# A change to a kernel

A Trainium2 kernel in Tile for eight cores. Each change is traced through the code before it is run; then its result is given, and at the end why.

## The inputs

From the reference program:

~~~python
kernel_name = 'mk_pixart_seq_d1_seqx_r2_deb1ea'
~~~

The reference program's inputs, by name, type and shape, before any split over the cores:

~~~text
x: bfloat16 [16, 512, 512]
ctx_1024: bfloat16 [16, 120, 512]
cond_1024: bfloat16 [16, 512]
L0_xcond_Wq: bfloat16 [512, 512]
L0_xcond_bq: bfloat16 [512]
L0_xcond_Wkv: bfloat16 [512, 1024]
L0_xcond_bkv: bfloat16 [1024]
L0_xcond_Wp: bfloat16 [512, 512]
L0_xcond_bp: bfloat16 [512]
L0_xcond_Wss_q: bfloat16 [512, 1024]
L0_xcond_bss_q: bfloat16 [1024]
L0_xcond_Wss_kv: bfloat16 [512, 1024]
L0_xcond_bss_kv: bfloat16 [1024]
~~~

## The kernel

This version passes the check below.

~~~python
import math
from concourse import act_sets, mybir
from concourse.masks import make_identity
from concourse.replica_groups import get_cc_xor_peer_info
BF = mybir.dt.bfloat16
F32 = mybir.dt.float32
ET = mybir.EngineType
AF = mybir.ActivationFunctionType
OP = mybir.AluOpType
AX = mybir.AxisListType
I32 = mybir.dt.int32
LIMIT = 1e25
WARM = 18
P = 128
NB = 2
S = 120
GROUPS = [list(range(8))]
W8 = ("core_a", "core_b", "hbm")
TANH_SET = [s.name for s in act_sets.SETS].index("exp_and_others")
LNEXP_SET = [s.name for s in act_sets.SETS].index("natural_log_exp_and_others")
def input_shard_spec():
    return {
        "x": (W8, None, None),
        "ctx_1024": (W8, None, None),
        "L0_xcond_Wss_q": (None, W8),
        "L0_xcond_bss_q": (W8,),
        "L0_xcond_Wss_kv": (None, W8),
        "L0_xcond_bss_kv": (W8,),
    }
class Plan:
    def __init__(self, bufs):
        self.bufs = bufs
        self.tasks = {}
    def add(self, name, engs, fn, deps=(), at=0.0, slot=None, uses=(), due=None):
        assert name not in self.tasks, name
        self.tasks[name] = dict(engs=engs, fn=fn, deps=list(deps) + [n.split(".")[0] for n in uses], at=at, slot=slot, uses=list(uses), due=due)
    def after(self, name, *others):
        self.tasks[name]["deps"] += others
    def run(self, free):
        done = set()
        for item in ORDER.split():
            name, eng = item.split(":")
            task = self.tasks[name]
            assert eng in task["engs"] and done.issuperset(task["deps"]), item
            task["fn"](eng)
            done.add(name)
        assert len(done) == len(self.tasks), set(self.tasks) - done
ORDER = """
ct:p th:a lnset:a sct:v ss:p w0:p ssm:v w1:p pre:p w2:p bn00:v w3:p bnc0:a xch:g late:q w4:p w5:p w6:p bn01:v
w7:p w8:p w9:p rs00:a w10:p w11:p rsc0:a w12:p xn00:v w13:p rs01:a w14:p xnc0:v xt00:p bnc1:v ctp0:p modt:p
bias:p mod:v biasv:v w15:p cm0a:v w16:p cm0b:a w17:p xm0a:v xm0b:a xn01:v kp0:p bn11:v rsc1:a xt10:p ke0:a
qp00:p bn10:v xnc1:v rs1:a vp0:p qe00:v xm10:a xn11:v xn10:v ctp1:p ve0:v s0:p cm1:a xt20:p bn20:v qp10:p
bn21:v xb2:g e0:a xt21:p qe10:v vp1:p xb1:g xm21:v kp1:p bn31:v rs2:a xb4:g xm20:a ve1:v pd0:p s1:p ke1:v
xn20:g r0:a po0:p xn21:v qp20:p bn30:v e1:a ot0:v qp21:p xb7:g qe20:v xt31:p xb5:g qe21:v rs3:a po1:p xm31:v
pd1:p s2:p xb0:g xn30:v xt30:p e2:a y0:p xm30:v xn31:g qp31:p yt0:v r1:a s3:p qe31:v qp30:p xb3:g e3:a ot1:v
xt41:p xb6:g qe30:v pd2:p po2:p xm41:v xt40:p r2:a s4:p xm40:v y1:p e4:a ot2:v pd3:p yt1:v qp41:p r3:a y2:p
qe41:v s5:p yt2:v pd4:p e5:a po3:p qp40:p ot3:v y3:p qe40:v r4:a s6:p yt3:v po4:p e6:a ot4:v pd5:p y4:p r5:a
s7:p yt4:v po5:p e7:a pd6:p ot5:v y5:p r6:a po6:p yt5:v pd7:p h0:p r7:a ot6:v y6:p po7:p yt6:v h1:p ot7:v
fine:v total:p flag:v y71:p y70:p yt71:v yt70:v
"""
def kernel(tc, ins, outs):
    nc = tc.nc
    out = outs[0]
    x, ctx, cond = ins["x"], ins["ctx_1024"], ins["cond_1024"]
    Wq, bq = ins["L0_xcond_Wq"], ins["L0_xcond_bq"]
    Wkv, bkv = ins["L0_xcond_Wkv"], ins["L0_xcond_bkv"]
    Wp, bp = ins["L0_xcond_Wp"], ins["L0_xcond_bp"]
    Wsq, bsq = ins["L0_xcond_Wss_q"], ins["L0_xcond_bss_q"]
    Wsk, bsk = ins["L0_xcond_Wss_kv"], ins["L0_xcond_bss_kv"]
    isq = 1.0 / math.sqrt(32.0)
    def act_set(i):
        nc.scalar.add_instruction(mybir.InstLoadActFuncSet(name=nc.get_next_instruction_name(), act_func_set_id=i, ins=[], outs=[]))
    with (
        tc.sbuf_pool(name="w", bufs=1) as wp,
        tc.sbuf_pool(name="wk", bufs=3) as wk,
        tc.sbuf_pool(name="wf", bufs=1) as wf,
        tc.psum_pool(name="ps", bufs=2) as ps,
        tc.psum_pool(name="pso", bufs=1) as pso,
        tc.psum_pool(name="pss", bufs=1) as pss,
        tc.manual_schedule(engines={ET.PE, ET.DVE, ET.Activation, ET.Pool, ET.SP}),
    ):
        act_set(TANH_SET)
        idn = wp.tile([P, P], BF, name="idn")
        make_identity(nc, idn[:])
        eps = wp.tile([P, 1], F32, name="eps")
        nc.vector.memset(eps[:], 1e-5)
        heat = wp.tile([P, 512], BF, name="heat")
        nc.vector.memset(heat[:], 0.0)
        ones = wp.tile([S, 32], BF, name="ones")
        nc.vector.memset(ones[:], 1.0)
        ones_f = wp.tile([P, 16], F32, name="ones_f")
        nc.vector.memset(ones_f[:], 1.0)
        c_sb = wp.tile([16, 512], BF, name="c_sb")
        nc.sync.dma_start(out=c_sb[:], in_=cond[:, :])
        wss = wp.tile([P, 2, 4, P], BF, name="wss")
        nc.sync.dma_start(out=wss[:, 0, :, :], in_=Wsq.rearrange("(p k) f -> p k f", k=4))
        nc.sync.dma_start(out=wss[:, 1, :, :], in_=Wsk.rearrange("(p k) f -> p k f", k=4))
        x_sb = [[wp.tile([P, 2, 512], BF, name=f"x_sb{b}{h}") for h in range(2)] for b in range(NB)]
        def load_x(b, h):
            nc.sync.dma_start(out=x_sb[b][h][:], in_=x[b].rearrange("(p j) c -> p j c", j=4)[:, 2 * h:2 * h + 2, :])
        load_x(0, 0)
        bss = wp.tile([16, 256], BF, name="bss")
        nc.gpsimd.dma_start(out=bss[:, 0:128], in_=bsq[:].partition_broadcast(16))
        nc.gpsimd.dma_start(out=bss[:, 128:256], in_=bsk[:].partition_broadcast(16))
        ctx_sb = wp.tile([S, NB, 512], BF, name="ctx_sb")
        nc.sync.dma_start(out=ctx_sb[:], in_=ctx.rearrange("b s c -> s b c"))
        wkv = wp.tile([P, 4, 1024], BF, name="wkv")
        nc.sync.dma_start(out=wkv[:, :, 0:512], in_=Wkv.rearrange("(k p) f -> p k f", p=P)[:, :, 0:512])
        bqk = wp.tile([8, P], BF, name="bqk")
        nc.sync.dma_start(out=bqk[0:4, :], in_=bq.rearrange("(m p) -> m p", p=P))
        nc.sync.dma_start(out=bqk[4:8, :], in_=bkv[0:512].rearrange("(m p) -> m p", p=P))
        wq = wp.tile([P, 4, 512], BF, name="wq")
        bv_bc = wp.tile([S, 512], BF, name="bv_bc")
        wpj = wp.tile([P, 4, 512], BF, name="wpj")
        bp_bc = wp.tile([P, 512], BF, name="bp_bc")
        def late_loads(e):
            for k in range(2):
                nc.sync.dma_start(out=wq[:, 2 * k:2 * k + 2, :], in_=Wq.rearrange("(k p) f -> p k f", p=P)[:, 2 * k:2 * k + 2, :])
            load_x(0, 1)
            nc.sync.dma_start(out=wkv[:, :, 512:1024], in_=Wkv.rearrange("(k p) f -> p k f", p=P)[:, :, 512:1024])
            nc.sync.dma_start(out=bv_bc[:], in_=bkv[512:1024].partition_broadcast(S))
            load_x(1, 0)
            load_x(1, 1)
            for k in range(4):
                nc.sync.dma_start(out=wpj[:, k, :], in_=Wp.rearrange("(k p) f -> p k f", p=P)[:, k, :])
            nc.sync.dma_start(out=bp_bc[:], in_=bp[:].partition_broadcast(P))
        AT = dict(c=10.8, wss=11.7, x00=12.7, bss=12.6, ctx=13.4, wk=15.0, bqk=15.2, wq=17.0, x01=17.9, wv=19.5, bv=19.9, x10=20.7, x11=21.5, wp=23.1, bp=23.5)
        th = wp.tile([P, 4, 16], F32, name="th")
        sct = wp.tile([P, 4, 16], BF, name="sct")
        ssm = wp.tile([16, 256], BF, name="ssm")
        ssr = wp.tile([16, NB, P], BF, name="ssr")
        mod = wp.tile([P, NB, 16], F32, name="mod")
        bqk_sb = wp.tile([P, 8], F32, name="bqk_sb")
        ev = [wp.tile([P, 8, 512], BF, name=f"ev{u}") for u in range(8)]
        cn = wp.tile([S, NB, 512], BF, name="cn")
        cT = wp.tile([P, 4, NB, S], BF, name="cT")
        kT = wp.tile([P, 4, NB, S], BF, name="kT")
        v_sb = [wp.tile([S, 512], BF, name=f"v_sb{b}") for b in range(NB)]
        hT = [wp.tile([P, 4, 512], BF, name=f"hT{b}") for b in range(NB)]
        qT = [wp.tile([P, 4, 512], BF, name=f"qT{b}") for b in range(NB)]
        guard = wp.tile([P, 2, 8], F32, name="guard")
        nc.vector.memset(guard[:], 0.0)
        nmc = wp.tile([S, 1], F32, name="nmc")
        sqc = wp.tile([S, 1], F32, name="sqc")
        stc = wp.tile([S, 6], F32, name="stc")
        mvc = wp.tile([S, 2], F32, name="mvc")
        lvc = wp.tile([S, NB], F32, name="lvc")
        rsc = wp.tile([S, NB], F32, name="rsc")
        T = {}
        plan = Plan({"g": 2, "o": 1, "d": 1, "s": 1})
        add = plan.add
        def bank(tag, shape, dt, name):
            return (ps if tag == "g" else pso).tile(shape, dt, name=name, tag=tag)
        for w in range(WARM):
            def f(e, w=w):
                if w == 0:
                    T["heat"] = bank("d", [P, 512], F32, "heat_ps")
                nc.tensor.matmul(T["heat"][:, 0:256], lhsT=heat[:, 0:P], rhs=heat[:, 0:256], start=True, stop=True)
            add(f"w{w}", {"p": 0.132}, f, at=12.5, deps=[f"w{w - 1}"] if w else [], slot=None if w else "d", uses=["w0"] if w else [])
        def f(e):
            T["ct"] = bank("g", [P, 4, 16], BF, "ct_ps")
            for k in range(4):
                nc.tensor.transpose(T["ct"][:, k, :], c_sb[:].rearrange("b (p k) -> b k p", k=4)[:, k, :], idn[0:16, 0:16])
        add("ct", {"p": 0.07}, f, at=AT["c"], slot="g")
        def f(e):
            nc.scalar.activation(out=th[:], in_=T["ct"][:], func=AF.Tanh, scale=0.5)
            act_set(LNEXP_SET)
        add("th", {"a": 0.2}, f, uses=["ct"])
        add("sct", {"v": 0.14}, lambda e: nc.vector.scalar_tensor_tensor(out=sct[:], in0=th[:], scalar=1.0, in1=T["ct"][:], op0=OP.add, op1=OP.mult), deps=["th"], uses=["ct"])
        add("lnset", {"a": 1.3}, lambda e: None, deps=["th"])
        def f(e):
            T["ss"] = bank("g", [16, 2, P], F32, "ss_ps")
            for t in range(2):
                for k in range(4):
                    nc.tensor.matmul(T["ss"][:, t, :], lhsT=sct[:, k, :], rhs=wss[:, t, k, :], start=(k == 0), stop=(k == 3))
        add("ss", {"p": 0.53}, f, deps=["sct"], at=11.5, slot="g")
        def f(e):
            nc.vector.scalar_tensor_tensor(out=ssm[:], in0=T["ss"][:].rearrange("b t c -> b (t c)"), scalar=0.5, in1=bss[:], op0=OP.mult, op1=OP.add)
            nc.vector.tensor_copy(out=wq[0:16, 0, 0:2], in_=ssm[:, 0:2])
        add("ssm", {"v": 0.4}, f, uses=["ss"], at=AT["bss"])
        add("late", {"q": 1.0}, late_loads, deps=["ssm"])
        def f(e):
            with tc.collective(replica_groups=GROUPS, shared_outs=[ssr[:]], sems=1) as cc:
                n = cc.remote_dma_broadcast_einops(ssr[:], ssm[:], remote_sem=cc.sems[0], rearrange="R (S b) (t c) -> S (R t) b c", sizes={"t": 2, "b": 2})
                cc.wait_inc(cc.sems[0], n, acquire=[ssr[:]])
        add("xch", {"g": 2.55}, f, deps=["ssm"])
        def f(e):
            T["pre"] = pss.tile([P, 4, 1024], BF, name="pre", tag="sp")
            T["prea"] = bank("o", [P, 512], BF, "prea")
        add("pre", {"p": 0.0}, f, deps=["ss"], slot="s+o")
        def f(e):
            T["bias"] = T["pre"][:, 2, 64:72]
            nc.tensor.transpose(T["bias"], bqk[:], idn[0:8, 0:8])
        add("bias", {"p": 0.03}, f, at=AT["bqk"], deps=["pre"])
        add("biasv", {"v": 0.08}, lambda e: nc.vector.tensor_copy(out=bqk_sb[:], in_=T["bias"]), deps=["bias"], uses=["pre.s"])
        def f(e):
            T["mod"] = T["pre"][:, 2, 0:32].rearrange("p (b c) -> p b c", b=NB)
            for b in range(NB):
                nc.tensor.transpose(T["mod"][:, b, :], ssr[:, b, :], idn[0:16, 0:16])
        add("modt", {"p": 0.09}, f, deps=["xch", "pre"])
        def f(e):
            nc.vector.tensor_scalar(out=mod[:, :, 0:8], in0=T["mod"][:, :, 0:8], scalar1=1.0, scalar2=None, op0=OP.add)
            nc.vector.tensor_copy(out=mod[:, :, 8:16], in_=T["mod"][:, :, 8:16])
        add("mod", {"v": 0.17}, f, deps=["modt"], uses=["pre.s"])
        xn = [wp.tile([P, 2, 512], BF, name=f"xn{i}") for i in range(4)]
        srcs = {"c0": (ctx_sb[:, 0, :], S, cn[:, 0, :]), "c1": (ctx_sb[:, 1, :], S, cn[:, 1, :])}
        for i in range(4):
            for j in range(2):
                srcs[f"{i}{j}"] = (x_sb[i // 2][i % 2][:, j, :], P, xn[i][:, j, :])
        def moments(group, eng, members, at):
            mv = wp.tile([P, len(members), 2], F32, name=f"mv_{group}")
            lv = wp.tile([P, 2, len(members)], F32, name=f"lv_{group}")
            if any(srcs[m][1] < P for m in members):
                nc.vector.memset(mv[:], 1.0)
            for g, m in enumerate(members):
                src, n, dst = srcs[m]
                if eng == "v":
                    sm = wp.tile([P, 6], F32, name=f"sm_{m}")
                    def f(e, src=src, n=n, sm=sm, g=g):
                        nc.vector.bn_stats(out=sm[0:n, :], in_=src)
                        nc.vector.bn_aggr(out=mv[0:n, g, :], in_=sm[0:n, :])
                    add(f"bn{m}", {"v": 0.8}, f, at=at[g])
                else:
                    def f(e, src=src, n=n, g=g):
                        j1 = wk.tile([P, 512], BF, name="junk")
                        nc.scalar.activation(out=j1[0:n, :], in_=src, func=AF.Identity, scale=-1.0 / 512, accum_out=mv[0:n, g, 0:1])
                        j2 = wk.tile([P, 512], BF, name="junk")
                        nc.scalar.activation(out=j2[0:n, :], in_=src, func=AF.Square, bias=mv[0:n, g, 0:1], accum_out=mv[0:n, g, 1:2])
                    add(f"bn{m}", {"a": 1.35}, f, at=at[g], deps=["lnset"])
            def f(e):
                nc.scalar.activation(out=lv[:, 0, :], in_=mv[:, :, 1], func=AF.Ln, bias=eps[:], scale=1.0 if eng == "v" else 1.0 / 512)
                nc.scalar.activation(out=lv[:, 1, :], in_=lv[:, 0, :], func=AF.Exp, scale=-0.5)
            add(f"rs{group}", {"a": 0.45}, f, deps=[f"bn{m}" for m in members] + ["lnset"])
            for g, m in enumerate(members):
                src, n, dst = srcs[m]
                add(f"xn{m}", {"v": 0.33, "g": 2.04} if m[0] in "23" else {"v": 0.33}, lambda e, src=src, n=n, dst=dst, g=g: (nc.vector if e == "v" else nc.gpsimd).tensor_scalar(out=dst, in0=src, scalar1=mv[0:n, g, 0:1], scalar2=lv[0:n, 1, g:g + 1], op0=OP.subtract if eng == "v" else OP.add, op1=OP.mult), deps=[f"rs{group}"])
        moments("c0", "a", ["c0"], [AT["ctx"]])
        moments("00", "v", ["00"], [AT["x00"]])
        moments("01", "v", ["01"], [AT["x00"]])
        moments("c1", "v", ["c1"], [AT["ctx"]])
        for i in range(1, 4):
            moments(str(i), "v", [f"{i}0", f"{i}1"], [AT[f"x{i // 2}{i % 2}"]] * 2)
        def modulate(e, out_, in_, b, k, t):
            s_, b_ = mod[:, b, 2 * k + t:2 * k + t + 1], mod[:, b, 8 + 2 * k + t:8 + 2 * k + t + 1]
            if e == "a":
                nc.scalar.activation(out=out_, in_=in_, func=AF.Identity, scale=s_, bias=b_)
            else:
                nc.vector.tensor_scalar(out=out_, in0=in_, scalar1=s_, scalar2=b_, op0=OP.mult, op1=OP.add)
        def f(e):
            for kk in range(2):
                T["ctp0", kk] = (T["prea"][:, 0:256] if kk else T["pre"][:, 0, 0:256]).rearrange("p (k q) -> p k q", k=2)
                for k in range(2):
                    c = (2 * kk + k) * P
                    nc.tensor.transpose(T["ctp0", kk][:, k, 0:S], cn[:, 0, c:c + P], idn[0:S, 0:S])
        add("ctp0", {"p": 0.25}, f, deps=["xnc0", "pre"])
        for kk in range(2):
            def f(e, kk=kk):
                for k in range(2):
                    modulate(e, cT[:, 2 * kk + k, 0, :], T["ctp0", kk][:, k, 0:S], 0, 2 * kk + k, 1)
            add(f"cm0{'ab'[kk]}", {["v", "a"][kk]: [0.5, 0.68][kk]}, f, deps=["mod", "ctp0"], uses=["pre." + "so"[kk]])
        def f(e):
            T["ctp1"] = bank("g", [P, 4, P], BF, "ctp")
            for k in range(4):
                nc.tensor.transpose(T["ctp1"][:, k, 0:S], cn[:, 1, k * P:(k + 1) * P], idn[0:S, 0:S])
        add("ctp1", {"p": 0.25}, f, deps=["xnc1"], slot="g")
        def f(e):
            for k in range(4):
                modulate(e, cT[:, k, 1, :], T["ctp1"][:, k, 0:S], 1, k, 1)
        add("cm1", {"a": 1.36, "v": 1.0}, f, deps=["mod"], uses=["ctp1"])
        def f(e):
            for kk in range(2):
                T["xt0", kk] = (T["prea"][:, 256:512] if kk else T["pre"][:, 0, 256:512]).rearrange("p (k q) -> p k q", k=2)
                for k in range(2):
                    c = (2 * kk + k) * P
                    nc.tensor.transpose(T["xt0", kk][:, k, :], xn[0][:, 0, c:c + P], idn[:])
        add("xt00", {"p": 0.26}, f, deps=["xn00", "pre"])
        for kk in range(2):
            def f(e, kk=kk):
                for k in range(2):
                    modulate(e, hT[0][:, 2 * kk + k, 0:P], T["xt0", kk][:, k, :], 0, 2 * kk + k, 0)
            add(f"xm0{'ab'[kk]}", {["v", "a"][kk]: [0.5, 0.7][kk]}, f, deps=["mod", "xt00"], uses=["pre." + "so"[kk]])
        CHUNKS = [(0,), (1,), (2, 3), (4, 5), (6, 7)]
        for i, us in enumerate(CHUNKS):
            b, n = us[0] // 4, len(us)
            q0 = us[0] % 4 * P
            for kk in range(n if i else 0):
                tag = "od"[(i + kk) % 2] if i < 3 else "g"
                kn = 4 // n
                def f(e, i=i, us=us, kk=kk, tag=tag, n=n, kn=kn, b=b):
                    T["xt", i, kk] = bank(tag, [P, kn, n, P], BF, "xtp")
                    for j, u in enumerate(us):
                        for k in range(kn):
                            c = (kn * kk + k) * P
                            nc.tensor.transpose(T["xt", i, kk][:, k, j, :], xn[u // 2][:, u % 2, c:c + P], idn[:])
                add(f"xt{i}{kk}", {"p": 0.26}, f, deps=[f"xn{u // 2}{u % 2}" for u in us], slot=tag)
                def f(e, i=i, kk=kk, b=b, n=n, kn=kn, q0=q0):
                    for k in range(kn):
                        modulate(e, hT[b][:, kn * kk + k, q0:q0 + n * P], T["xt", i, kk][:, k, :, :].rearrange("p j q -> p (j q)"), b, kn * kk + k, 0)
                add(f"xm{i}{kk}", {"a": 0.91, "v": 0.64} if n == 2 else {"a": 1.4, "v": 1.0}, f, deps=["mod"], uses=[f"xt{i}{kk}"])
        def evac_bias(e, out_, in_, col):
            if e == "v":
                nc.vector.tensor_tensor(out=out_, in0=in_, in1=bqk_sb[:, col:col + in_.shape[1]].unsqueeze(2).to_broadcast([P, in_.shape[1], in_.shape[2]]), op=OP.add)
            else:
                for i in range(in_.shape[1]):
                    nc.scalar.activation(out=out_[:, i, :], in_=in_[:, i, :], func=AF.Identity, bias=bqk_sb[:, col + i:col + i + 1])
        for b in range(NB):
            def f(e, b=b):
                T["kp", b] = bank("g", [P, 4, S], F32, "kp")
                for m in range(4):
                    for k in range(4):
                        nc.tensor.matmul(T["kp", b][:, m, :], lhsT=wkv[:, k, m * P:(m + 1) * P], rhs=cT[:, k, b, :], start=(k == 0), stop=(k == 3))
            add(f"kp{b}", {"p": 1.0}, f, deps=["cm1"] if b else ["cm0a", "cm0b", f"w{WARM - 1}"], at=AT["wk"], slot="g")
            add(f"ke{b}", {"v": 0.57, "a": 0.98}, lambda e, b=b: evac_bias(e, kT[:, :, b, :], T["kp", b][:], 4), deps=["biasv"], uses=[f"kp{b}"])
        for b in range(NB):
            def f(e, b=b):
                T["vp", b] = bank("g", [S, 512], F32, "vp")
                for k in range(4):
                    nc.tensor.matmul(T["vp", b][:], lhsT=cT[:, k, b, :], rhs=wkv[:, k, 512:1024], start=(k == 0), stop=(k == 3))
            add(f"vp{b}", {"p": 1.05}, f, deps=["cm1"] if b else ["cm0a", "cm0b"], at=AT["wv"], slot="g")
            add(f"ve{b}", {"v": 0.6}, lambda e, b=b: nc.vector.tensor_tensor(out=v_sb[b][:], in0=T["vp", b][:], in1=bv_bc[:], op=OP.add), uses=[f"vp{b}"], at=AT["bv"])
        for i, us in enumerate(CHUNKS):
            b, n = us[0] // 4, len(us)
            q0 = us[0] % 4 * P
            for mm in range(n):
                mn = 4 // n
                def f(e, i=i, b=b, mm=mm, n=n, mn=mn, q0=q0):
                    T["qp", i, mm] = bank("g", [P, mn, n * P], F32, "qp")
                    for mi in range(mn):
                        m = mn * mm + mi
                        for k in range(4):
                            nc.tensor.matmul(T["qp", i, mm][:, mi, :], lhsT=wq[:, k, m * P:(m + 1) * P], rhs=hT[b][:, k, q0:q0 + n * P], start=(k == 0), stop=(k == 3))
                add(f"qp{i}{mm}", {"p": 1.08}, f, deps=[f"xm{i}{kk}" for kk in range(n)] if i else ["xm0a", "xm0b"], at=AT["wq"], slot="g")
                add(f"qe{i}{mm}", {"v": 0.6, "a": 0.72 if n == 2 else 0.98}, lambda e, i=i, b=b, mm=mm, n=n, mn=mn, q0=q0: evac_bias(e, qT[b][:, mn * mm:mn * mm + mn, q0:q0 + n * P], T["qp", i, mm][:], mn * mm), deps=["biasv"], uses=[f"qp{i}{mm}"])
        pr = {}
        for u in range(8):
            b = u // 4
            q0 = u % 4 * P
            i = [i for i, us in enumerate(CHUNKS) if u in us][0]
            def f(e, u=u, b=b, q0=q0):
                T["sp", u] = pss.tile([P, 4, 4, P], F32, name="sp", tag="sp")
                for m in range(4):
                    for j in range(4):
                        nc.tensor.matmul(T["sp", u][0:S, j, m, :], lhsT=kT[32 * j:32 * j + 32, m, b, :], rhs=qT[b][32 * j:32 * j + 32, m, q0:q0 + P], start=True, stop=True)
            add(f"s{u}", {"p": 0.26}, f, deps=[f"ke{b}"] + [f"qe{i}{mm}" for mm in range(len(CHUNKS[i]))], slot="s")
            def f(e, u=u):
                pr[u] = wk.tile([S, 4, 4, P], BF, name="pr")
                nc.scalar.activation(out=pr[u][:], in_=T["sp", u][0:S], func=AF.Exp, scale=isq, accum_out=guard[0:S, 1, u:u + 1])
            add(f"e{u}", {"a": 1.87}, f, uses=[f"s{u}"])
        xb, yt = {}, {}
        for u in range(8):
            b, j = u // 4, u % 4
            xb[u] = wp.tile([P, 512], F32, name=f"xb{u}")
            yt[u] = wp.tile([P, 512], BF, name=f"yt{u}")
            add(f"xb{u}", {"g": 1.11}, lambda e, u=u, b=b, j=j: nc.gpsimd.tensor_tensor(out=xb[u][:], in0=x_sb[b][j // 2][:, j % 2, :], in1=bp_bc[:], op=OP.add), at=AT["bp"], deps=["xch"])
            def f(e, u=u):
                if u < 7:
                    T["d", u] = bank("d", [P, 4, P], F32, "dp")[:]
                else:
                    last = pss.tile([P, 4, 4, P], F32, name="last", tag="sp")
                    T["d", u], T["o", u] = last[:, 0], last[:, 1]
                for m in range(4):
                    for j in range(4):
                        nc.tensor.matmul(T["d", u][32 * j:32 * j + 32, m, :], lhsT=ones[:], rhs=pr[u][:, j, m, :], start=True, stop=True)
            add(f"pd{u}", {"p": 0.27}, f, deps=[f"e{u}"], slot="d" if u < 7 else "s")
            def f(e, u=u, b=b):
                if u < 7:
                    T["o", u] = bank("o", [P, 4, P], F32, "op")[:]
                for m in range(4):
                    for j in range(4):
                        nc.tensor.matmul(T["o", u][32 * j:32 * j + 32, m, :], lhsT=v_sb[b][:, 128 * m + 32 * j:128 * m + 32 * j + 32], rhs=pr[u][:, j, m, :], start=True, stop=True)
            if u < 7:
                add(f"po{u}", {"p": 0.27}, f, deps=[f"e{u}", f"ve{b}"], slot="o")
            else:
                add(f"po{u}", {"p": 0.27}, f, deps=[f"e{u}", f"ve{b}"], uses=["pd7"])
            def f(e, u=u):
                T["ld", u] = wk.tile([P, 4, P], F32, name="ld")
                nc.scalar.activation(out=T["ld", u][:], in_=T["d", u], func=AF.Ln)
                T["rd", u] = wk.tile([P, 4, P], F32, name="rd")
                nc.scalar.activation(out=T["rd", u][:], in_=T["ld", u][:], func=AF.Exp, scale=-1.0, accum_out=guard[:, 0, u:u + 1])
            add(f"r{u}", {"a": 1.22}, f, uses=[f"pd{u}"])
            def f(e, u=u):
                T["oT", u] = wk.tile([P, 4, P], BF, name="oT")
                nc.vector.tensor_tensor(out=T["oT", u][:], in0=T["o", u], in1=T["rd", u][:], op=OP.mult)
            add(f"ot{u}", {"v": 0.6}, f, deps=[f"r{u}"] + ([] if u < 7 else ["po7"]), uses=[f"po{u}" if u < 7 else "pd7"])
            def f(e, u=u):
                if u < 6:
                    T["y", u] = bank("g", [P, 512], F32, "yp")
                for k in range(4):
                    nc.tensor.matmul(T["y", u][:], lhsT=T["oT", u][:, k, :], rhs=wpj[:, k, :], start=(k == 0), stop=(k == 3))
            if u < 7:
                add(f"y{u}", {"p": 1.05}, f, deps=[f"ot{u}"], at=AT["wp"], slot="g" if u < 6 else None, uses=[] if u < 6 else ["h0"])
            if u < 7:
                add(f"yt{u}", {"v": 0.6}, lambda e, u=u: nc.vector.tensor_tensor(out=yt[u][:], in0=T["y", u][:], in1=xb[u][:], op=OP.add), deps=[f"xb{u}", f"y{u}"], uses=[f"y{u}" if u < 6 else "h0"], due=3.0 * (7 - u))
        def warm(name, slot, n, after):
            def f(e):
                T[slot] = bank("g", [P, 512], F32, "yp")
                for i in range(n):
                    nc.tensor.matmul(T[slot][:], lhsT=heat[:, 0:P], rhs=heat[:], start=True, stop=True)
            add(name, {"p": 0.263 * n}, f, deps=[after], slot="g")
        warm("h0", ("y", 6), 2, "s7")
        warm("h1", ("y7", 0), 4, "po7")
        for hh in range(2):
            def f(e, hh=hh):
                if hh == 1:
                    T["y7", hh] = bank("g", [P, 512], F32, "yp")
                for k in range(4):
                    nc.tensor.matmul(T["y7", hh][:, 0:256], lhsT=T["oT", 7][:, k, :], rhs=wpj[:, k, 256 * hh:256 * hh + 256], start=(k == 0), stop=(k == 3))
            add(f"y7{hh}", {"p": 0.53}, f, deps=["ot7", "h1"], slot="g" if hh else None, uses=[] if hh else ["h1"])
            add(f"yt7{hh}", {"v": 0.34}, lambda e, hh=hh: nc.vector.tensor_tensor(out=yt[7][:, 256 * hh:256 * hh + 256], in0=T["y7", hh][:, 0:256], in1=xb[7][:, 256 * hh:256 * hh + 256], op=OP.add), deps=["xb7", f"y7{hh}"], uses=["y71" if hh else "h1"])
        fine = wp.tile([P, 16], F32, name="fine")
        count = wp.tile([P, 1], F32, name="count")
        flag = wp.tile([16, 16], BF, name="flag")
        flags = wp.tile([16, 8, 16], BF, name="flags")
        def f(e):
            nc.vector.tensor_scalar(out=fine[:], in0=guard[:].rearrange("p a u -> p (a u)"), scalar1=LIMIT, scalar2=None, op0=OP.is_lt)
            nc.vector.tensor_reduce(out=count[:], in_=fine[:], axis=AX.X, op=OP.add)
        add("fine", {"v": 0.25}, f, deps=[f"r{u}" for u in range(8)])
        def f(e):
            T["total"] = bank("d", [16, 16], F32, "total")
            nc.tensor.matmul(T["total"][:], lhsT=ones_f[:, 0:16], rhs=count[:].to_broadcast([P, 16]), start=True, stop=True)
        add("total", {"p": 0.06}, f, deps=["fine"], slot="d")
        add("flag", {"v": 0.1}, lambda e: nc.vector.tensor_scalar(out=flag[:], in0=T["total"][:], scalar1=P * 16 - 0.5, scalar2=None, op0=OP.is_lt), uses=["total"])
        plan.after("y70", "total")
        plan.after("yt70", "flag")
        plan.after("modt", "ctp0", "xt00")
        plan.after("xt00", "w14")
        plan.after("ctp0", "w14")
        plan.after("bias", "modt")
        plan.after("xn00", "ssm")
        plan.after("xn01", "xm0a")
        plan.after("bnc1", "xn00", "xnc0")
        plan.after("xm0a", "cm0a")
        plan.after("xm0b", "cm0b")
        plan.after("rsc1", "xm0b")
        plan.after("rs1", "xm0b")
        plan.after("bn10", "xm0a")
        plan.after("bn11", "xm0a")
        plan.after("ctp1", "modt")
        plan.after("xn01", "xn00", "xnc0")
        plan.run({"p": 8.6, "a": 10.3, "v": 8.9, "g": 11.0, "q": 12.0, "w": 0.0})
        PARTS = [(u, slice(0, 512)) for u in range(7)] + [(7, slice(0, 256)), (7, slice(256, 512))]
        def gather(cc, src, dst, lo, hi):
            for arm in tc.SwitchCoreId([ET.Pool, ET.SP], n=128):
                rank = arm.logical % 8
                if rank != 0:
                    info = get_cc_xor_peer_info(arm.logical, rank)
                    for sem, (u, cs) in list(zip(cc.sems, PARTS))[lo:hi]:
                        cc.remote_dma(dst[u][:, rank, cs], src[u][:, cs], remote_sem=sem, pid=info.peer_pid, routing_id=info.peer_routing_id, dma_engine_mask=info.peer_dma_mask)
                else:
                    if lo == 0:
                        cc.wait_entry_barrier(synchronizes=[])
                    tot = sum(get_cc_xor_peer_info(arm.logical, r).peer_dma_mask.bit_count() for r in range(1, 8))
                    for sem, (u, cs) in list(zip(cc.sems, PARTS))[lo:hi]:
                        b, j = u // 4, u % 4
                        ov = out.rearrange("(r b) (p j) c -> b j p r c", b=2, j=4)[b, j]
                        if u < 7:
                            nc.sync.dma_start(out=ov[:, 0, :], in_=src[u][:, :])
                        cc.wait_inc(sem, tot, acquire=[dst[u][:, :, cs]])
                        nc.sync.dma_start(out=ov[:, 1:8, cs], in_=dst[u][:, 1:8, cs])
                    if hi == len(PARTS):
                        nc.sync.dma_start(out=ov[:, 0, :], in_=src[7][:, :])
        with tc.collective(replica_groups=GROUPS, shared_outs=[e[:] for e in ev] + [flags[:]], sems=10) as cc:
            gather(cc, yt, ev, 0, 7)
            n = cc.remote_dma_broadcast_einops(flags[:], flag[:], remote_sem=cc.sems[9], repeat="R p f -> S p R f")
            gather(cc, yt, ev, 7, 9)
            cc.wait_inc(cc.sems[9], n, acquire=[flags[:]])
        worst = wp.tile([1, 1], I32, name="worst")
        nc.vector.tensor_reduce(out=worst[:], in_=flags[0:1, :, 0], axis=AX.X, op=OP.max)
        redo = nc.values_load(worst[0:1, 0:1], min_val=0, max_val=1)
        with tc.If(redo > 0):
            for u in range(8):
                b, q0 = u // 4, u % 4 * P
                sp = pss.tile([P, 4, 4, P], F32, name="sp", tag="sp")
                for m in range(4):
                    for j in range(4):
                        nc.tensor.matmul(sp[:, j, m, 0:S], lhsT=qT[b][32 * j:32 * j + 32, m, q0:q0 + P], rhs=kT[32 * j:32 * j + 32, m, b, :], start=True, stop=True)
                mx = wf.tile([P, 4, 4], F32, name="mx")
                nc.vector.tensor_reduce(out=mx[:], in_=sp[:, :, :, 0:S], axis=AX.X, op=OP.max)
                nm = wf.tile([P, 4, 4], F32, name="nm")
                nc.vector.tensor_scalar(out=nm[:], in0=mx[:], scalar1=-isq, scalar2=None, op0=OP.mult)
                pe = wf.tile([P, 4, 4, S], BF, name="pe")
                den = wf.tile([P, 4, 4], F32, name="den")
                for j in range(4):
                    for m in range(4):
                        nc.scalar.activation(out=pe[:, j, m, :], in_=sp[:, j, m, 0:S], func=AF.Exp, scale=isq, bias=nm[:, j, m:m + 1], accum_out=den[:, j, m:m + 1])
                rc = wf.tile([P, 4, 4], F32, name="rc")
                nc.vector.reciprocal(out=rc[:], in_=den[:])
                pn = wf.tile([P, 4, 4, S], BF, name="pn")
                nc.vector.tensor_tensor(out=pn[:], in0=pe[:], in1=rc[:].unsqueeze(3).to_broadcast([P, 4, 4, S]), op=OP.mult)
                pr2 = wk.tile([S, 4, 4, P], BF, name="pr")
                for h in range(2):
                    tp = ps.tile([S, 2, 4, P], BF, name="tp", tag="g")
                    for j in range(2):
                        for m in range(4):
                            nc.tensor.transpose(tp[:, j, m, :], pn[:, 2 * h + j, m, :], idn[:])
                    nc.scalar.copy(out=pr2[:, 2 * h:2 * h + 2, :, :], in_=tp[:])
                op = pso.tile([P, 4, P], F32, name="op", tag="o")
                for m in range(4):
                    for j in range(4):
                        nc.tensor.matmul(op[32 * j:32 * j + 32, m, :], lhsT=v_sb[b][:, 128 * m + 32 * j:128 * m + 32 * j + 32], rhs=pr2[:, j, m, :], start=True, stop=True)
                oT = wk.tile([P, 4, P], BF, name="oT")
                nc.scalar.copy(out=oT[:], in_=op[:])
                yp = ps.tile([P, 512], F32, name="yp", tag="g")
                for k in range(4):
                    nc.tensor.matmul(yp[:], lhsT=oT[:, k, :], rhs=wpj[:, k, :], start=(k == 0), stop=(k == 3))
                nc.vector.tensor_tensor(out=yt[u][:], in0=yp[:], in1=xb[u][:], op=OP.add)
            with tc.collective(replica_groups=GROUPS, shared_outs=[e[:] for e in ev], sems=9) as cc2:
                gather(cc2, yt, ev, 0, 9)
~~~

## The check

Each version is built for the chip and then run in the instruction-level simulator with its race detector on. The run must end, and the outputs must be finite and agree with the reference within bounds. A version can fail by a data race, a semaphore race, a deadlock, NaN or inf, wrong values, a read of memory that it has not written, or a refusal by the build. The simulator fills memory that was never written with NaN and refuses most reads of bytes that still belong to an earlier tile. Tile gives a tile its slot at its first write; tiles of one tag take their slots in the order in which the code first writes them, while other ready work may be reordered; a deadlock over slots is found when the kernel is built.

## Change 1, to the kernel above

~~~diff
--- before.py
+++ after.py
@@ -9,7 +9,7 @@
 OP = mybir.AluOpType
 AX = mybir.AxisListType
 I32 = mybir.dt.int32
-LIMIT = 1e25
+LIMIT = 1e17
 WARM = 18
 P = 128
 NB = 2
@@ -51,12 +51,12 @@
 bias:p mod:v biasv:v w15:p cm0a:v w16:p cm0b:a w17:p xm0a:v xm0b:a xn01:v kp0:p bn11:v rsc1:a xt10:p ke0:a
 qp00:p bn10:v xnc1:v rs1:a vp0:p qe00:v xm10:a xn11:v xn10:v ctp1:p ve0:v s0:p cm1:a xt20:p bn20:v qp10:p
 bn21:v xb2:g e0:a xt21:p qe10:v vp1:p xb1:g xm21:v kp1:p bn31:v rs2:a xb4:g xm20:a ve1:v pd0:p s1:p ke1:v
-xn20:g r0:a po0:p xn21:v qp20:p bn30:v e1:a ot0:v qp21:p xb7:g qe20:v xt31:p xb5:g qe21:v rs3:a po1:p xm31:v
-pd1:p s2:p xb0:g xn30:v xt30:p e2:a y0:p xm30:v xn31:g qp31:p yt0:v r1:a s3:p qe31:v qp30:p xb3:g e3:a ot1:v
-xt41:p xb6:g qe30:v pd2:p po2:p xm41:v xt40:p r2:a s4:p xm40:v y1:p e4:a ot2:v pd3:p yt1:v qp41:p r3:a y2:p
-qe41:v s5:p yt2:v pd4:p e5:a po3:p qp40:p ot3:v y3:p qe40:v r4:a s6:p yt3:v po4:p e6:a ot4:v pd5:p y4:p r5:a
-s7:p yt4:v po5:p e7:a pd6:p ot5:v y5:p r6:a po6:p yt5:v pd7:p h0:p r7:a ot6:v y6:p po7:p yt6:v h1:p ot7:v
-fine:v total:p flag:v y71:p y70:p yt71:v yt70:v
+xn20:g r0:a po0:p xn21:v qp20:p bn30:v e1:a ot0:v gd0:v qp21:p xb7:g qe20:v xt31:p xb5:g qe21:v rs3:a po1:p
+xm31:v pd1:p s2:p xb0:g xn30:v xt30:p e2:a y0:p xm30:v xn31:g qp31:p yt0:v r1:a s3:p qe31:v qp30:p xb3:g e3:a
+ot1:v gd1:v xt41:p xb6:g qe30:v pd2:p po2:p xm41:v xt40:p r2:a s4:p xm40:v y1:p e4:a ot2:v gd2:v pd3:p yt1:v
+qp41:p r3:a y2:p qe41:v s5:p yt2:v pd4:p e5:a po3:p qp40:p ot3:v gd3:v y3:p qe40:v r4:a s6:p yt3:v po4:p e6:a
+ot4:v gd4:v pd5:p y4:p r5:a s7:p yt4:v po5:p e7:a pd6:p ot5:v gd5:v y5:p r6:a po6:p yt5:v pd7:p h0:p r7:a ot6:v
+gd6:v y6:p po7:p yt6:v h1:p ot7:v gd7:v fine:v total:p flag:v y71:p y70:p yt71:v yt70:v
 """
 def kernel(tc, ins, outs):
     nc = tc.nc
@@ -117,7 +117,8 @@
             for k in range(2):
                 nc.sync.dma_start(out=wq[:, 2 * k:2 * k + 2, :], in_=Wq.rearrange("(k p) f -> p k f", p=P)[:, 2 * k:2 * k + 2, :])
             load_x(0, 1)
-            nc.sync.dma_start(out=wkv[:, :, 512:1024], in_=Wkv.rearrange("(k p) f -> p k f", p=P)[:, :, 512:1024])
+            for k in range(2):
+                nc.sync.dma_start(out=wkv[:, 2 * k:2 * k + 2, 512:1024], in_=Wkv.rearrange("(k p) f -> p k f", p=P)[:, 2 * k:2 * k + 2, 512:1024])
             nc.sync.dma_start(out=bv_bc[:], in_=bkv[512:1024].partition_broadcast(S))
             load_x(1, 0)
             load_x(1, 1)
@@ -138,8 +139,7 @@
         v_sb = [wp.tile([S, 512], BF, name=f"v_sb{b}") for b in range(NB)]
         hT = [wp.tile([P, 4, 512], BF, name=f"hT{b}") for b in range(NB)]
         qT = [wp.tile([P, 4, 512], BF, name=f"qT{b}") for b in range(NB)]
-        guard = wp.tile([P, 2, 8], F32, name="guard")
-        nc.vector.memset(guard[:], 0.0)
+        guard = wp.tile([P, 8], F32, name="guard")
         nmc = wp.tile([S, 1], F32, name="nmc")
         sqc = wp.tile([S, 1], F32, name="sqc")
         stc = wp.tile([S, 6], F32, name="stc")
@@ -344,8 +344,8 @@
             add(f"s{u}", {"p": 0.26}, f, deps=[f"ke{b}"] + [f"qe{i}{mm}" for mm in range(len(CHUNKS[i]))], slot="s")
             def f(e, u=u):
                 pr[u] = wk.tile([S, 4, 4, P], BF, name="pr")
-                nc.scalar.activation(out=pr[u][:], in_=T["sp", u][0:S], func=AF.Exp, scale=isq, accum_out=guard[0:S, 1, u:u + 1])
-            add(f"e{u}", {"a": 1.87}, f, uses=[f"s{u}"])
+                nc.scalar.activation(out=pr[u][:], in_=T["sp", u][0:S], func=AF.Exp, scale=isq)
+            add(f"e{u}", {"a": 1.77}, f, uses=[f"s{u}"])
         xb, yt = {}, {}
         for u in range(8):
             b, j = u // 4, u % 4
@@ -376,8 +376,12 @@
                 T["ld", u] = wk.tile([P, 4, P], F32, name="ld")
                 nc.scalar.activation(out=T["ld", u][:], in_=T["d", u], func=AF.Ln)
                 T["rd", u] = wk.tile([P, 4, P], F32, name="rd")
-                nc.scalar.activation(out=T["rd", u][:], in_=T["ld", u][:], func=AF.Exp, scale=-1.0, accum_out=guard[:, 0, u:u + 1])
-            add(f"r{u}", {"a": 1.22}, f, uses=[f"pd{u}"])
+                nc.scalar.activation(out=T["rd", u][:], in_=T["ld", u][:], func=AF.Exp, scale=-1.0)
+            add(f"r{u}", {"a": 1.15}, f, uses=[f"pd{u}"])
+            def f(e, u=u):
+                both = wf.tile([P, 4, P], BF, name="both")
+                nc.vector.scalar_tensor_tensor(out=both[:], in0=T["d", u], scalar=1.0, in1=T["rd", u][:], op0=OP.mult, op1=OP.add, accum_out=guard[:, u:u + 1])
+            add(f"gd{u}", {"v": 0.66}, f, deps=[f"r{u}"], uses=[f"pd{u}"])
             def f(e, u=u):
                 T["oT", u] = wk.tile([P, 4, P], BF, name="oT")
                 nc.vector.tensor_tensor(out=T["oT", u][:], in0=T["o", u], in1=T["rd", u][:], op=OP.mult)
@@ -407,19 +411,19 @@
                     nc.tensor.matmul(T["y7", hh][:, 0:256], lhsT=T["oT", 7][:, k, :], rhs=wpj[:, k, 256 * hh:256 * hh + 256], start=(k == 0), stop=(k == 3))
             add(f"y7{hh}", {"p": 0.53}, f, deps=["ot7", "h1"], slot="g" if hh else None, uses=[] if hh else ["h1"])
             add(f"yt7{hh}", {"v": 0.34}, lambda e, hh=hh: nc.vector.tensor_tensor(out=yt[7][:, 256 * hh:256 * hh + 256], in0=T["y7", hh][:, 0:256], in1=xb[7][:, 256 * hh:256 * hh + 256], op=OP.add), deps=["xb7", f"y7{hh}"], uses=["y71" if hh else "h1"])
-        fine = wp.tile([P, 16], F32, name="fine")
+        fine = wp.tile([P, 8], F32, name="fine")
         count = wp.tile([P, 1], F32, name="count")
         flag = wp.tile([16, 16], BF, name="flag")
         flags = wp.tile([16, 8, 16], BF, name="flags")
         def f(e):
-            nc.vector.tensor_scalar(out=fine[:], in0=guard[:].rearrange("p a u -> p (a u)"), scalar1=LIMIT, scalar2=None, op0=OP.is_lt)
+            nc.vector.tensor_scalar(out=fine[:], in0=guard[:], scalar1=LIMIT, scalar2=None, op0=OP.is_lt)
             nc.vector.tensor_reduce(out=count[:], in_=fine[:], axis=AX.X, op=OP.add)
-        add("fine", {"v": 0.25}, f, deps=[f"r{u}" for u in range(8)])
+        add("fine", {"v": 0.25}, f, deps=[f"gd{u}" for u in range(8)])
         def f(e):
             T["total"] = bank("d", [16, 16], F32, "total")
             nc.tensor.matmul(T["total"][:], lhsT=ones_f[:, 0:16], rhs=count[:].to_broadcast([P, 16]), start=True, stop=True)
         add("total", {"p": 0.06}, f, deps=["fine"], slot="d")
-        add("flag", {"v": 0.1}, lambda e: nc.vector.tensor_scalar(out=flag[:], in0=T["total"][:], scalar1=P * 16 - 0.5, scalar2=None, op0=OP.is_lt), uses=["total"])
+        add("flag", {"v": 0.1}, lambda e: nc.vector.tensor_scalar(out=flag[:], in0=T["total"][:], scalar1=P * 8 - 0.5, scalar2=None, op0=OP.is_lt), uses=["total"])
         plan.after("y70", "total")
         plan.after("yt70", "flag")
         plan.after("modt", "ctp0", "xt00")
~~~

### Trace

1. The hunks in order.
 - `LIMIT` goes from 1e25 to 1e17.
 - `ORDER` gains `gd0:v` to `gd7:v`, each placed directly behind `ot{u}:v`.
 - `late_loads`: the load of `wkv[:, :, 512:1024]` becomes two, over `2 * k:2 * k + 2`.
 - `guard` goes from `[P, 2, 8]` to `[P, 8]`, and its memset goes.
 - `e{u}` loses `accum_out`.
 - `r{u}` loses `accum_out`. The new task `gd{u}` on the vector engine reads `T["d", u]` (PSUM, tag `d`, or `last[:, 0]` of tag `sp` for u = 7) and `T["rd", u]`, and writes `both` (pool `wf`) and `guard[:, u:u + 1]`.
 - `fine` becomes `[P, 8]`, reads `guard[:]` and depends on `gd0` to `gd7`.
 - `flag` compares with `P * 8 - 0.5`.

2. The split load. For k = 0 the rows are `0:2`, for k = 1 `2:4`. Together they cover the four blocks of columns 512 to 1023, and source and destination are both `[128, 2, 512]`. Its readers `vp{b}` use `wkv[:, k, 512:1024]`, which the two writes fill. This closes.

3. `guard` without the memset: is every byte written before `fine` reads it? Each `gd{u}` writes column u on all 128 partitions, since its operands are `[P, 4, P]`. u runs over 0 to 7, and `fine` has `deps=[f"gd{u}" for u in range(8)]`. The old rows 120 to 127 of the `e` half, which needed the memset, no longer exist. Closed by the full-height `both[:]`.

4. The count. `fine` holds 8 ones per partition when all is well, `count` is 8, and `total` sums 128 partitions to 1024. `P * 8 - 0.5` is 1023.5, so `flag` is 0. One failure gives 1023 and `flag` 1. The constants agree.

5. The operands of `gd{u}`. `in0` is fp32 in PSUM, `in1` fp32 in SBUF, the output bf16 in SBUF. The Trainium skill, "PSUM — Partial Sum Buffer", allows a VectorE instruction at most one tensor input from PSUM; here there is one. `both` occupies 1024 bytes per partition in a single slot, and its eight tiles are written by one engine in turn. `rd` has three slots; `r{u+3}` must follow `gd{u}`, and `r3` stands after `gd0` in `ORDER`. Nothing here fails.

6. `gd{u}` gives the tile `T["d", u]` a second reader. Before, only `r{u}` read it, and `bank("d", ...)` draws from `pso`, where `bufs=1`. So `pd{u+1}`, which makes and first writes the next `d` tile, now needs `gd{u}` to have finished, as well as `r{u}`. `Plan.run` asserts only `done.issuperset(task["deps"])`; `pd{u+1}` has `deps=[f"e{u}"]` of its own u, so no assertion checks the slot. The order in `ORDER` decides: a pair with `gd{u}` first is safe, and one with `pd{u+1}` first rings if something `gd{u}` waits for, directly or through any engine's queue, stands behind `pd{u+1}` on the tensor engine.

7. The first pairs. `ot0:v gd0:v ... po1:p xm31:v pd1:p`: `gd0` stands before `pd1`. `ot1:v gd1:v ... pd2:p`: `gd1` before `pd2`. `ot2:v gd2:v pd3:p`: `gd2` before `pd3`. These three slots are released by work already ahead.

8. The middle pair. The text reads `qp41:p r3:a y2:p qe41:v s5:p yt2:v pd4:p e5:a po3:p qp40:p ot3:v gd3:v`. Here `pd4` stands before `gd3`. Could `gd3` simply run early, while `pd4` waits on the tensor engine for the slot? `gd3` needs `r3`, which is free to run. But on the vector engine it stands behind `ot3`, and the kernel's `tc.manual_schedule(engines={ET.PE, ET.DVE, ...})` fixes the order of that engine.

9. What `ot3` needs: `in0=T["o", u]`, written by `po3`, with `uses=[f"po{u}"...]`. `po3` runs on the tensor engine and stands behind `pd4` there, also in manual order. The Trainium skill, "TensorE: Matmul & The Clock Gate", states that matmuls start and complete in program order, and only weight loads are pulled ahead. So `po3` cannot pass `pd4`.

10. The chain closes: `pd4` waits for the single `d` slot, held by the tile of `pd3` until `gd3` has read it. `gd3` waits behind `ot3`; `ot3` waits for `po3`; `po3` waits behind `pd4`. In the version before, the `d` tile of u = 3 had `r3` as its only reader, and `r3` stands on the scalar engine ahead of `pd4`, needing only `pd3`, so the same order was harmless.

11. Does any other copy of the slot break the ring? For u < 7 every `d` tile comes from `bank("d", ...)` in `pso` with one slot, and only u = 7 uses `last`. `po3` uses tag `o`, whose earlier tile `T["o", 2]` is released by `ot2`, so it adds no escape. No release can come before `gd3`, since that is a genuine access of the tile.

12. The remaining pairs. `ot4:v gd4:v pd5:p` is in order. `po5:p e7:a pd6:p ot5:v gd5:v` has `pd6` ahead of `gd5`, but `po5` and `r5` both stand before `pd6`, so `ot5` and `gd5` can run while `pd6` waits; that pair has no ring. `total` takes the `d` slot after `gd6`. For u = 7 the `last` tile lies in tag `sp` and `gd7` reads it before the end; the later `sp` tiles come only in the `If`.

13. Weighing. The load, guard coverage, thresholds and operand rules hold. The ring of step 10 does not depend on timing: the order of the two engines and the one-slot pool force it on every schedule. It is a wait over a slot, which is found when the kernel is built, before any value is computed. The forecast is a deadlock at `pd4`, with `gd3` as the accessor that never gets its turn.

Verdict before the run: it deadlocks (chance of passing: 4 in 100).

### Result

The version deadlocked.

~~~text
concourse.bass_interp.DeadlockException: Deadlock detected!
Tile dp_839 (needed by I-840, InstMatmult from kernel.py::363) is waiting for a slot of tag 'd' of pool 'pso' (bufs=1); all of that tag's slots are held by dp_784.
If the tiles on a line above must be live at the same time, raise bufs= for their tag or give some of them another tag.
Core 0, ins I-841, InstMatmult from kernel.py::363 deadlocked waiting for instruction I-840, InstMatmult from kernel.py::363 to start in instruction I-841
Core 0, ins I-842, InstMatmult from kernel.py::363 deadlocked waiting for instruction I-840, InstMatmult from kernel.py::363 to start in instruction I-842
Core 0, ins I-844, InstMatmult from kernel.py::363 deadlocked waiting for instruction I-841, InstMatmult from kernels/tile_own_6
~~~

## Trying a fix

Step 10 found this ring: I-840 is likely the first matmul of `pd4`, and `dp_839` waits for the one `d` slot, held by `dp_784`, likely the tile of `pd3`. `pd4` must follow `gd3` in `ORDER`; `pd6` moves behind `gd5` likewise.

~~~diff
--- before.py
+++ after.py
@@ -55,6 +55,6 @@
 xm31:v pd1:p s2:p xb0:g xn30:v xt30:p e2:a y0:p xm30:v xn31:g qp31:p yt0:v r1:a s3:p qe31:v qp30:p xb3:g e3:a
 ot1:v gd1:v xt41:p xb6:g qe30:v pd2:p po2:p xm41:v xt40:p r2:a s4:p xm40:v y1:p e4:a ot2:v gd2:v pd3:p yt1:v
-qp41:p r3:a y2:p qe41:v s5:p yt2:v pd4:p e5:a po3:p qp40:p ot3:v gd3:v y3:p qe40:v r4:a s6:p yt3:v po4:p e6:a
-ot4:v gd4:v pd5:p y4:p r5:a s7:p yt4:v po5:p e7:a pd6:p ot5:v gd5:v y5:p r6:a po6:p yt5:v pd7:p h0:p r7:a ot6:v
+qp41:p r3:a y2:p qe41:v s5:p yt2:v e5:a po3:p qp40:p ot3:v gd3:v pd4:p y3:p qe40:v r4:a s6:p yt3:v po4:p e6:a
+ot4:v gd4:v pd5:p y4:p r5:a s7:p yt4:v po5:p e7:a ot5:v gd5:v pd6:p y5:p r6:a po6:p yt5:v pd7:p h0:p r7:a ot6:v
 gd6:v y6:p po7:p yt6:v h1:p ot7:v gd7:v fine:v total:p flag:v y71:p y70:p yt71:v yt70:v
 """
~~~

`po3` now precedes `pd4` on the tensor engine, so `ot3` and `gd3` can finish and free the `d` slot. `r4` still follows `pd4`, and `po4` still follows `ot3`. From `pd1` to `pd6`, every `pd` stands behind the previous `gd`. The remaining risk is a fault hidden by the deadlock, such as the accumulator form of `scalar_tensor_tensor` in `gd{u}` or its sums against `LIMIT`; neither looks wrong in the printed code. Chance of passing: 90 in 100.

The patched version passed the check.

The run confirms that the reordering clears the deadlock with every other hunk kept; the patched version was not run on a chip. It does not prove the `pd6` move, which leaves each engine's order unchanged. "`pd4` must follow `gd3` in `ORDER`" overstates: by the code, `po3` ahead of `pd4` already breaks the ring, even with `gd3` later in the text; that smaller move was not run. The patch cures the fault and gives up issuing `pd4` before `po3` and `qp40`.

## Why change 1 failed

A one-slot tag hands its slot on only after every reader of the old tile, and each engine keeps its place in `ORDER`. Both halves come from the code: `bufs=1` on `pso` and `tc.manual_schedule`. Before the change the scalar engine alone read the tile, and `r3` needed nothing queued behind `pd4`. `Plan.run` asserts the engine, `deps` and that every task is done, but nothing about slots, so it let the new order through.

On a chip. The build stops while the instructions are being ordered, so no program exists and nothing reaches a chip.

The trace in hindsight. Steps 8 to 10 decided the case and hold. Step 6 is wrong that `Plan.run` asserts only `done.issuperset(task["deps"])`: the same line also asserts `eng in task["engs"]`, and the end asserts that all tasks are done. Neither covers a slot, so its conclusion stands. Step 12 recounts correctly that `po5:p` and `r5:a` precede `pd6:p`, so that pair closes no ring. Step 8 took the fixed vector order from the name `tc.manual_schedule`; the deadlock agrees with that reading. The patched version keeps the split load, `guard` without its memset and the 1023.5 threshold, and it passes with all of them together.

To carry over. When a hand-ordered kernel gives a single-slot tile a later reader on another engine, check for each trip that nothing this reader waits for, directly or through any engine's queue, stands behind the next first write of that tag on the writing engine.
